# A change to a kernel

A Trainium2 kernel in raw Bass. Each change is traced through the code before it is run; then its result is given, and at the end why.

## The inputs

From the reference program:

~~~python
kernel_name = 'mk_sandwich_d1_jaxref_r4_f5bb2b'
~~~

The reference program's inputs, by name, type and shape:

~~~text
L0_attn_x: float32 [8, 512, 256]
L0_attn_Wqk_t: float32 [256, 256]
L0_attn_Wv_t: float32 [256, 256]
L0_attn_Wo_t: float32 [256, 256]
L0_attn_tau_t: float32 [16, 1, 1]
L0_attn_Wqk_c: float32 [256, 256]
L0_attn_Wv_c: float32 [256, 256]
L0_attn_Wo_c: float32 [256, 256]
L0_attn_tau_c: float32 [8, 1, 1]
L0_attn_ln1_w: float32 [256]
L0_attn_ln1_b: float32 [256]
L0_attn_ln2_w: float32 [256]
L0_attn_ln2_b: float32 [256]
L0_attn_gamma1: float32 [256]
L0_attn_gamma2: float32 [256]
L0_ffn_w_router: float32 [256, 8]
L0_ffn_w1: float32 [8, 256, 1024]
L0_ffn_b1: float32 [8, 1024]
L0_ffn_w2: float32 [8, 1024, 256]
L0_ffn_b2: float32 [8, 256]
~~~

## The kernel

This version passes the check below. Parts that the changes do not touch are left out, as marked.

~~~python
import math
from contextlib import ExitStack
import numpy as np
import concourse.bass as bass
from concourse import mybir
B, N, D = 8, 512, 256
H, DH = 16, 16
CH, CDH = 8, 32
NE, HID = 8, 1024
EPS = 1e-5
P = 128
C = N // P
KC = D // P
TOK = B * N
TROWS = 256
TH = TROWS // P
TILES = (2 * TOK + NE * (TROWS - 1)) // TROWS
# ... lines 18 to 22 left out
GROUPS = H // 4
SETS = 2 * GROUPS
UNITS = 4 * SETS
KA = 102
PRE_USES, POST_USES = 7, 22
BANK = POST_USES // 2
LOADS = 16 * 14
CONST = {}
# ... lines 31 to 36 left out
NCONST = _at
VEC = {}
_at = 0
for _name, _width in [("gamma1", D), ("gamma2", D), ("tau_t", H), ("tau_c", 2), ("ln1_w", KC), ("ln1_b", KC),
                      ("ln2_w", KC), ("ln2_b", KC), ("router", KC * NE)]:
# ... lines 42 to 74 stand in the diff
    body(B + 1, 1, att=False, late=True)
def at_least(eng, sem, value):
    if not isinstance(value, int) or value > 0:
        eng.wait_ge(sem, value)
def wait_alone(eng, sem, value, spare):
    eng.wait_ge(sem, value)
    eng.sem_inc(spare, 1)
class Chain:
    def __init__(self, eng, sem, per):
        self.eng, self.sem, self.per, self.n, self.b = eng, sem, per, 0, 0
    def did(self, ins):
        ins.then_inc(self.sem, 1)
        self.n += 1
    def at(self, b):
        assert self.n in (0, self.per), (self.n, self.per)
        self.b, self.n = b, 0
    def wait(self, spare=None):
        self.eng.wait_ge(self.sem, self.b * self.per + self.n)
        if spare is not None:
            self.eng.sem_inc(spare, 1)
def program(nc, x, weights, vecs, consts, experts1, experts2, out):
    f32, bf16, i32, u32 = mybir.dt.float32, mybir.dt.bfloat16, mybir.dt.int32, mybir.dt.uint32
    ACT, ALU, AX = mybir.ActivationFunctionType, mybir.AluOpType, mybir.AxisListType
    ds = bass.ds
# ... lines 99 to 102 left out
    ys = nc.dram_tensor("choice_rows", (2 * TOK + TILES * TROWS, D), f32, kind="Internal").ap()
    outer = ExitStack()
    with outer:
        def make(ctx):
            return (lambda n, s, d: ctx.enter_context(nc.sbuf_tensor(n, s, d)),
                    lambda n, s, d: ctx.enter_context(nc.psum_tensor(n, s, d)),
                    lambda n: ctx.enter_context(nc.semaphore(n)))
        sb, _, sem = make(outer)
        alone = sem("alone")
        X = sb("X", [P, B * C, D], f32)
        KT = sb("KT", [P, NCONST], f32)
# ... lines 114 to 117 left out
        def rsqrt(v, chain, out_ap, var, y, t):
            chain.did(v.tensor_scalar(y.bitcast(i32), var.bitcast(i32), -0.5, 1597463007.0, ALU.mult, ALU.add))
            chain.wait()
            for n in range(3):
                chain.did(v.tensor_tensor(t, y, y, ALU.mult))
                chain.wait()
                chain.did(v.scalar_tensor_tensor(t, t, -0.5, var, ALU.mult, ALU.mult))
                chain.wait()
                chain.did(v.scalar_tensor_tensor(out_ap if n == 2 else y, t, 1.5, y, ALU.add, ALU.mult))
                chain.wait()
        def stats(v, chain, src, st, mv, var, y, t, r):
            v.sem_inc(alone, 1)
            for c in range(C):
                chain.did(v.bn_stats(st[:, c, :], src(c)))
            chain.wait(alone)
            for c in range(C):
                chain.did(v.bn_aggr(mv[:, c, :], st[:, c, :]))
            chain.wait()
            chain.did(v.tensor_scalar_add(var, mv[:, :, 1], EPS))
            chain.wait()
            rsqrt(v, chain, r, var, y, t)
        STATS = 19
        mix = ExitStack()
        with mix:
            sb, pb, sem = make(mix)
            W = sb("W", [P, 6, KC, D], f32)
            wqk, wv, wo, wqkc, wvt, woc = range(6)
            VV = sb("VV", [P, NVEC], f32)
            MU = sb("MU", [P, B * C], f32)
            RS = sb("RS", [P, B * C], f32)
            ST = sb("ST", [P, C, 6], f32)
            MV = sb("MV", [P, C, 2], f32)
            SM = sb("SM", [P, 4, 2, C], f32)
# ... lines 151 to 158 left out
            OPA = sb("OPA", [KA, 2, 8 * N], bf16)
            OPB = sb("OPB", [KA, 2, 8 * N], bf16)
            VA = sb("VA", [P, 2, C, H, 32], f32)
            E = sb("E", [P, 2, 4, 2, N], f32)
            OT = sb("OT", [P, GROUPS, N], f32)
            ON = sb("ON", [P, C, D], f32)
            REC = sb("REC", [P, C, H], f32)
# ... lines 166 to 186 left out
            TF = sb("TF", [P, C, NE], f32)
# ... lines 188 to 192 left out
            PS = pb("PS", [P, 2, 2, N], f32)
            PO = pb("PO", [P, N], f32)
            PA = pb("PA", [P, N], f32)
            PB = pb("PB", [P, 2, N], f32)
# ... lines 197 to 204 stand in the diff
            pre_full, pre_free = sem("pre_full"), sem("pre_free")
            post_full = sem("post_full")
            post_free = [sem("post_free0"), sem("post_free1")]
            q_written = sem("q_written")
            op_loaded = [sem("op_loaded0"), sem("op_loaded1")]
            s_full, e_ready, pv_done, po_read = sem("s_full"), sem("e_ready"), sem("pv_done"), sem("po_read")
# ... lines 211 to 217 left out
            def emptied(eng, b, j):
                eng.wait_ge(post_free[j % 2], BANK * b + j // 2 + 2)
            block = mix.enter_context(nc.Block())
            @block.sync
# ... lines 222 to 234 stand in the diff
                    sp.dma_start(qs[m].rearrange("x p n -> p x n"), QP[:, m, :, :]).then_inc(q_written, 16)
                def store_norms(b):
                    at_least(sp, np_ready, b + 1)
                    sp.dma_start(ns, NP[:, :, :]).then_inc(q_written, 16)
                def load(b, m):
                    wait_alone(sp, q_written, 48 * (b + 1), alone)
                    at_least(sp, s_full, UNITS * b - UNITS // 2 * (1 - m))
# ... lines 242 to 245 left out
                    for k in range(6):
                        sp.dma_start(a[DH * k:DH * k + DH], src[order_a[k]]).then_inc(op_loaded[m], 16)
                        sp.dma_start(o[DH * k:DH * k + DH], src[order_b[k]]).then_inc(op_loaded[m], 16)
                    nv = ns[8 * m:8 * m + 8].rearrange("h x n -> x h n")
                    sp.dma_start(a[6 * DH:6 * DH + 3], nv).then_inc(op_loaded[m], 16)
                    sp.dma_start(o[6 * DH + 3:6 * DH + 6], nv).then_inc(op_loaded[m], 16)
                def att(b, par, pos, first):
# ... lines 253 to 255 left out
                def clear(b, par):
                    at_least(sp, rows_free, b + 1)
                    sp.dma_start(rows.rearrange("(e b p r) f -> b p e (r f)", e=NE, b=B, p=P)[ds(b, 1)]
                                 .rearrange("a p e f -> (a p) e f"),
                                 ZERO[:, :].unsqueeze(1).to_broadcast([P, NE, C * ROW])).then_inc(rows_clear, 16)
                do["clear"] = clear
                def sq(b, par):
# ... lines 263 to 266 left out
                do["sq"] = sq
                schedule(sp, do)
            @block.gpsimd
            def _(pool):
                g = nc.gpsimd
                pool.sem_inc(rows_free, 1)
                g.memset(VA[:, :, :, :, :], 1.0).then_inc(setup_pool, 1)
# ... lines 274 to 279 stand in the diff
                        pool.wait_ge(qf_ready, KC * b + m + 1)
                        g.tensor_tensor(SQ[:, m, :], QF[:, m, :], QF[:, m, :], ALU.mult).then_inc(sq_ready, 1)
                    return step
                do["qk0"], do["qk1"] = qk(0), qk(1)
                def residual(b, par):
                    at_least(pool, z3_ready, b)
                    mus, rss = SM2[:, 4, :], SM2[:, 5, :]
                    pool.wait_ge(rs_ready, b + 1)
                    g.tensor_copy(mus, MU[:, ds(C * b, C)]).then_inc(x1_links, 1)
                    g.tensor_copy(rss, RS[:, ds(C * b, C)]).then_inc(x1_links, 1)
# ... lines 290 to 296 left out
                def prefix(b, par):
                    pool.wait_ge(rows_clear, 16 * (b + 1))
                    wait_alone(pool, slot_ready, b + 1, alone)
# ... lines 300 to 303 left out
                    pool.wait_ge(sent, 16 * 2 * C * (b + 1))
                    pool.sem_inc(rows_free, 1)
                do["prefix"] = prefix
                schedule(pool, do)
# ... lines 308 to 314 stand in the diff
                def takep(b, j):
                    act.wait_ge(post_full, POST_USES * b + j + 1)
# ... lines 317 to 327 stand in the diff
                        at_least(act, sq_ready, KC * b)
                        at_least(act, qp_ready, KC * b)
                        at_least(act, q_written, 48 * b)
                        a.copy(QF[:, m, :], PA[:, :]).then_inc(qf_ready, 1)
                        a.copy(QP[:, m, 0, :], PA[:, :]).then_inc(pre_free, 1)
                    return step
                do["qk0"], do["qk1"] = qk(0), qk(1)
                def vv(i):
                    def step(b, par):
                        take(b, 5 + i)
                        at_least(act, pv_done, SETS * (b - 1))
                        a.copy(VA[:, par, 2 * i:2 * i + 2, :, 0:DH],
                               PA[:, :].rearrange("p (c h d) -> p c h d", c=2, h=H)).then_inc(pre_free, 1)
                    return step
                do["v0"], do["v1"] = vv(0), vv(1)
                def ontok(b, par):
                    for m in range(KC):
                        a.copy(OTN[:, m, :], takep(b, 4 + m)).then_inc(post_free[m], 1)
                do["ontok"] = ontok
                def x2t(b, par):
                    for k in range(KC):
                        affine(X2T[:, k, :], takep(b, 8 + k), vec("ln2_w")[:, k:k + 1], vec("ln2_b")[:, k:k + 1]
                               ).then_inc(post_free[k], 1)
                do["x2t"] = x2t
                def qkc(b, par):
                    for i in range(2):
                        a.copy(QC[:, 2 * i:2 * i + 2, :], takep(b, 10 + i).rearrange("p (c e) -> p c e", c=2)
                               ).then_inc(post_free[i], 1)
                do["qkc"] = qkc
                def mixc(b, par):
                    a.copy(MB[:, :, :], takep(b, 14).rearrange("p (k e) -> p k e", k=2)).then_inc(post_free[0], 1)
                do["mix"] = mixc
                def weff(b, par):
                    a.copy(WE[:, :, :], takep(b, 15).rearrange("p (k e) -> p k e", k=2)).then_inc(post_free[1], 1)
                do["weff"] = weff
                def z3t(b, par):
                    for k in range(KC):
                        a.copy(Z3T[:, k, :], takep(b, 18 + k)).then_inc(post_free[k], 1)
# ... lines 366 to 371 stand in the diff
                        h = 2 * (pos % 2) + i
                        u = 4 * s + h
                        act.wait_ge(s_full, UNITS * b + u + 1)
                        a.activation(E[:, s % 2, h, :, :], PS[:, u % 2, :, :], ACT.Exp,
                                     scale=vec("tau_t")[:, 4 * (s // 2) + h:4 * (s // 2) + h + 1]).then_inc(e_ready, 1)
                do["att"] = att
                def evacuate(b, g):
# ... lines 379 to 381 left out
                    a.copy(OT[:, g, :], PO[:, :]).then_inc(po_read, 1)
# ... lines 383 to 389 left out
                do["drain"] = lambda b, par: evacuate(b, GROUPS - 1)
                def dist(b, par):
                    act.wait_ge(l_ready, b + 1)
                    for k in range(2):
                        a.activation(LX[:, k, :], L[:, k, :], ACT.Exp, bias=LS[:, 1, k:k + 1],
# ... lines 395 to 397 left out
                    act.wait_ge(lg_ready, b + 1)
                    a.activation(PR[:, :, :], LG[:, :, :], ACT.Exp).then_inc(pr_ready, 1)
                do["logits"] = logits
                schedule(act, do)
# ... lines 402 to 421 stand in the diff
                def takep(b, j):
                    dve.wait_ge(post_full, POST_USES * b + j + 1)
                    return PB[:, j % 2, :]
                def xs(b, c, n=1):
# ... lines 426 to 432 stand in the diff
                        dve.wait_ge(x_rest, 16 * (B - 1))
# ... lines 434 to 457 stand in the diff
                        pre.did(v.tensor_copy(QP[:, m, 1, :], QR[:, m, :]))
                        pre.wait()
                        v.tensor_tensor(QP[:, m, 2, :], QR[:, m, :], QP[:, m, 1, :], ALU.subtract).then_inc(qp_ready, 1)
                    return step
                do["qk0"], do["qk1"] = qk(0), qk(1)
                def sq(b, par):
                    take(b, 4)
                    v.tensor_copy(NF[:, 0, :], PA[0:H, :]).then_inc(pre_free, 1)
                    dve.wait_ge(pre_free, PRE_USES * b + 5)
                    pre.did(v.tensor_copy(NP[:, 0, :], NF[:, 0, :]))
                    pre.wait()
                    pre.did(v.tensor_tensor(NF[:, 1, :], NF[:, 0, :], NP[:, 0, :], ALU.subtract))
                    pre.wait()
                    pre.did(v.tensor_copy(NP[:, 1, :], NF[:, 1, :]))
# ... lines 472 to 486 stand in the diff
                    return MV2, r
                def proj(b, par):
                    dve.wait_ge(x1_ready, 2 * (b + 1))
                    dve.sem_inc(alone, 1)
                    for i in range(2):
                        v.tensor_tensor(X1[:, 2 * i:2 * i + 2, :], takep(b, 6 + i).rearrange("p (c e) -> p c e", c=2),
                                        X1[:, 2 * i:2 * i + 2, :], ALU.add).then_inc(post_free[i], 1)
# ... lines 494 to 500 left out
                def gram(b, par):
                    v.tensor_copy(GS[:, :, :], takep(b, 12)[:, 0:2 * P].rearrange("p (k e) -> p k e", k=2)).then_inc(post_free[0], 1)
                    emptied(dve, b, 12)
                    v.tensor_tensor(DG[:, :, :], GS[:, :, :], const("ident").unsqueeze(1).to_broadcast([P, 2, P]),
                                    ALU.mult).then_inc(dg_ready, 1)
                do["gram"] = gram
                def dist(b, par):
                    ps = takep(b, 13)[:, 0:2 * P].rearrange("p (k e) -> p k e", k=2)
# ... lines 509 to 517 left out
                        post.did(v.tensor_scalar_mul(L[:, k, :], L[:, k, :], vec("tau_c")[:, k:k + 1]))
# ... lines 519 to 555 left out
                def logits(b, par):
                    post.b = b
                    ps = takep(b, 20)[:, 0:C * NE].rearrange("p (c e) -> p c e", e=NE)
# ... lines 559 to 587 left out
                def prefix(b, par):
# ... lines 589 to 603 left out
                    post.did(v.reduce_sum(SF[:, :, :], RK[:, 1:3, :, :], AX.X))
                    post.wait()
                    v.tensor_copy(SLOT[:, :, :], SF[:, :, :]).then_inc(slot_ready, 1)
                do["prefix"] = prefix
                schedule(dve, do)
            @block.tensor
# ... lines 610 to 617 stand in the diff
                def givep(b, j):
                    pe.wait_ge(post_free[j % 2], BANK * b + j // 2 + 1)
                    return PB[:, j % 2, :]
                do = {}
                def pv(b, par, s, jc):
                    g, jp = s // 2, s % 2
                    if jc == 0:
                        pe.wait_ge(e_ready, UNITS * b + 4 * s + 4)
                        if s == 0:
                            pe.wait_ge(pre_free, PRE_USES * (b + 1))
# ... lines 628 to 634 left out
                def att(b, par, pos, first):
# ... lines 636 to 650 left out
                def att_end(b, par, pos, first):
                    if pos > 1:
                        pv(b, par, pos // 2 - 1, pos % 2)
                    elif not first:
                        pv(b - 1, 1 - par, SETS - 1, pos % 2)
                do["att_end"] = att_end
                def drain(b, par):
# ... lines 658 to 671 stand in the diff
                        for k in range(KC):
                            i = t.matmul(ps[:, :], W[:, wqk, k, m * P:m * P + P], XT[:, k, :], start=(k == 0), stop=(k == KC - 1))
                        i.then_inc(pre_full, 1)
                    return step
                do["qk0"], do["qk1"] = qk(0), qk(1)
                def sq(b, par):
                    ps = give(b, 4)
# ... lines 679 to 681 left out
                    i.then_inc(pre_full, 1)
                do["sq"] = sq
                def vv(i):
                    def step(b, par):
                        ps = give(b, 5 + i)
                        for c in range(2):
                            for k in range(KC):
                                cc = 2 * i + c
                                ins = t.matmul(ps[:, c * D:c * D + D], XT[:, k, cc * P:cc * P + P], W[:, wv, k, :],
                                               start=(k == 0), stop=(k == KC - 1))
# ... lines 692 to 705 stand in the diff
                    for m in range(KC):
                        ps = givep(b, 4 + m)
                        for c in range(C):
                            i = t.transpose(ps[:, c * P:c * P + P], ON[:, c, m * P:m * P + P], ident)
                        i.then_inc(post_full, 1)
                do["ontok"] = ontok
                def rows_times(b, j, lhs, rhs):
                    for i in range(2):
                        ps = givep(b, j + i)
                        for c in range(2):
                            for k in range(KC):
                                cc = 2 * i + c
                                ins = t.matmul(ps[:, c * D:c * D + D], lhs[:, k, cc * P:cc * P + P], rhs(k),
# ... lines 719 to 724 stand in the diff
                do["proj"] = proj
                def x2t(b, par):
                    pe.wait_ge(z2_ready, b + 1)
                    for k in range(KC):
                        ps = givep(b, 8 + k)
                        for c in range(C):
                            i = t.transpose(ps[:, c * P:c * P + P], Z2[:, c, k * P:k * P + P], ident)
                        i.then_inc(post_full, 1)
                do["x2t"] = x2t
                def qkc(b, par):
# ... lines 735 to 738 left out
                def gram(b, par):
                    emptied(pe, b, 10)
                    emptied(pe, b, 11)
                    ps = givep(b, 12)
# ... lines 743 to 748 left out
                def dist(b, par):
                    pe.wait_ge(dg_ready, b + 1)
                    ps = givep(b, 13)
# ... lines 752 to 756 left out
                def mixc(b, par):
                    pe.wait_ge(at_ready, b + 1)
                    ps = givep(b, 14)
# ... lines 760 to 763 left out
                def weff(b, par):
                    emptied(pe, b, 14)
                    ps = givep(b, 15)
# ... lines 767 to 776 left out
                def z3t(b, par):
                    pe.wait_ge(z3_ready, b + 1)
                    for k in range(KC):
                        ps = givep(b, 18 + k)
                        for c in range(C):
                            i = t.transpose(ps[:, c * P:c * P + P], PAY[:, c, k * P:k * P + P], ident)
                        i.then_inc(post_full, 1)
                do["z3t"] = z3t
                def logits(b, par):
                    emptied(pe, b, 18)
                    emptied(pe, b, 19)
                    ps = givep(b, 20)
# ... lines 789 to 792 left out
                    i.then_inc(post_full, 1)
                do["logits"] = logits
                def prefix(b, par):
                    pe.wait_ge(oh_ready, b + 1)
                    ps = givep(b, 21)
                    sel = OH[:, 2, :, :].rearrange("p c e -> p (c e)")
                    t.matmul(ps[:, 0:C * NE], const("lower"), sel, start=True, stop=True)
                    t.matmul(ps[:, C * NE:2 * C * NE], const("ones"), sel, start=True, stop=True).then_inc(post_full, 1)
# ... lines 801 to 807 stand in the diff
    ds = bass.ds
    IND = bass.IndirectOffsetOnAxis
    HC = HID // P
# ... lines 811 to 815 left out
    with ctx:
        sb, pb, sem = make(ctx)
# ... lines 818 to 822 left out
        TF = sb("TFE", [P, 6, TILES], f32)
# ... lines 824 to 828 left out
        XG = sb("XG", [P, 2, TH, ROW], f32)
# ... lines 830 to 837 left out
        HP = sb("HP", [P, 2, 2, HC, TROWS], f32r)
# ... lines 839 to 843 left out
        PT = pb("PT", [P, KC, TROWS], f32)
        PH = pb("PH", [P, PAIRS, 2, TROWS], f32)
        PY = pb("PY", [P, 2, TH, D], f32)
# ... lines 847 to 874 left out
        def _(dve):
# ... lines 876 to 891 left out
            tile, expert, first, n_rows, rank, t = (TF[:, i, :] for i in range(6))
# ... lines 893 to 999 left out
        def _(pool):
# ... lines 1001 to 1027 left out
            def do(t, r, n):
                sm, nm = other(r, n, -1)
                if not isinstance(t, int) or t < TILES:
                    pool.wait_ge(ix_ready[r], n + 2)
                if is_tile(t):
                    gather_second(t, r, n)
                if is_tile(t + 3):
                    gather_first(t + 3, *other(r, n, 3))
                if is_tile(t - 1):
                    pool.wait_ge(gy_ready, t)
                    at_least(pool, y_ready, 3 * (t - 2))
                    g.tensor_tensor(BW[:, sm, :, :], WG2[:, sm, HC * D:].unsqueeze(1).to_broadcast([P, TH, D]),
                                    GY[:, sm, 0, :].unsqueeze(2).to_broadcast([P, TH, D]), ALU.mult).then_inc(b2_ready, 1)
                    for q in range(DVE2, PAIRS):
                        pool.wait_ge(w2_hi, PAIRS * (t - 1) + q + 1)
                        g.tensor_tensor(piece(W2P[:, 1, :], q), piece(WG2[:, sm, :], q),
                                        piece(W2P[:, 0, :], q).bitcast(f32), ALU.subtract).then_inc(w2_lo_pool, 1)
                if is_tile(t + 2):
                    gather_rows(t + 2, r, n + 1)
                if is_tile(t - 2):
                    wait_alone(pool, y_ready, 3 * (t - 1), alone)
                    for i in range(TH):
                        g.indirect_dma_start(out=ys, out_offset=IND(ap=DI[:, r, i:i + 1], axis=0),
                                             in_=Y[:, r, i, :], in_offset=None).then_inc(y_sent[r], 16)
# ... lines 1052 to 1055 left out
        def _(act):
            a = nc.scalar
            def do(t, r, n):
                s1, n1 = other(r, n, 1)
                sm, nm = other(r, n, -1)
                for j in range(PAIRS):
                    if j < 2 and is_tile(t - 1):
                        if j == 0:
                            act.wait_ge(w2_gathered[sm], 16 * (nm + 1))
                            at_least(act, y_full, t - 1)
                        for q in (2 * j, 2 * j + 1):
                            a.copy(piece(W2P[:, 0, :], q), piece(WG2[:, sm, :], q)).then_inc(w2_hi, 1)
                    if is_tile(t):
                        act.wait_ge(h_full, PAIRS * t + j + 1)
                        at_least(act, h_lo, PAIRS * (t - 1) + j + 1)
                        if j == 0:
                            act.wait_ge(b1_ready, t + 1)
                        for c in (2 * j, 2 * j + 1):
                            a.activation(HF[:, c, :], PH[:, j, c % 2, :], ACT.Gelu_apprx_tanh,
                                         bias=B1[:, r, c:c + 1]).then_inc(h_raw, 1)
                        act.wait_ge(h_raw, HC * t + 2 * j + 2)
                        at_least(act, y_full, t - 1)
                        a.copy(HP[:, r, 0, 2 * j:2 * j + 2, :], HF[:, 2 * j:2 * j + 2, :]).then_inc(h_hi, 1)
                if is_tile(t + 2):
                    act.wait_ge(w1_gathered[r], 16 * (n + 2))
                    if is_tile(t):
                        act.wait_ge(h_raw, HC * (t + 1))
                        act.wait_ge(h_full, PAIRS * (t + 1))
                    a.copy(B1[:, r, :], WG1[:, r, KC * HID:]).then_inc(b1_ready, 1)
                    for q in range(PAIRS):
                        a.copy(piece(W1P[:, r, 0, :], q), piece(WG1[:, r, :], q)).then_inc(w1_hi, 1)
            over_turns(act, do)
        @block.tensor
        def _(pe):
            m = nc.tensor
            terms = ((0, 0), (0, 1), (1, 0))
            def do(t, r, n):
# ... lines 1093 to 1106 left out
                if is_tile(t + 1):
                    pe.wait_ge(x_gathered[s1], 16 * TH * (n1 + 1))
                    at_least(pe, x_lo, t + 1)
                    for k in range(KC):
                        for i in range(TH):
                            last = m.transpose(PT[:, k, i * P:i * P + P], XG[:, s1, i, k * P:k * P + P], const("ident"))
                    last.then_inc(xt_full, 1)
                if is_tile(t - 1):
                    if is_tile(t - 3):
                        pe.wait_ge(y_ready, 3 * (t - 2))
                    for i in range(TH):
                        for c in range(HC):
# ... lines 1119 to 1123 left out
                                else:
                                    pe.wait_ge(w2_lo_pool, (PAIRS - DVE2) * (t - 1) + q - DVE2 + 1)
                            for a, o in terms:
                                last = m.matmul(PY[:, sm, i, :], HP[:, sm, a, c, i * P:i * P + P], W2P[:, o, c * D:(c + 1) * D],
# ... lines 1128 to 1201 stand in the diff
        at, w = CONST[name]
        a[:, at:at + w] = np.broadcast_to(value, (P, w))
    p, q = np.arange(P)[:, None], np.arange(P)[None, :]
    put("ident", p == q)
# ... lines 1206 to 1218 left out
def kernel(**inputs):
# ... lines 1220 to 1228 left out
    vecs = np.zeros((P, NVEC), np.float32)
    for name, value in [("gamma1", g["gamma1"]), ("gamma2", g["gamma2"]), ("tau_t", g["tau_t"].reshape(-1)),
# ... lines 1231 to 1234 left out
        at, w = VEC[name]
# ... lines 1236 to 1252 left out
~~~

## The check

Each version is built for the chip and then run in the instruction-level simulator with its race detector on. The run must end, and the outputs must be finite and agree with the reference within bounds. A version can fail by a data race, a semaphore race, a deadlock, NaN or inf, wrong values, a read of memory that it has not written, or a refusal by the build. The simulator fills memory that was never written with NaN and refuses most reads of bytes that still belong to an earlier tile.

## Change 1, to the kernel above

~~~diff
--- before.py
+++ after.py
@@ -42,33 +42,35 @@
     VEC[_name] = (_at, _width)
     _at += _width
 NVEC = _at
-PRE_AT = {0: ["norm1"], 3: ["xt"], 4: ["qk0"], 5: ["qk1"], 7: ["sq"], 14: ["v0"], 15: ["v1"]}
-POST_AT = {3: ["residual"], 4: ["untok"], 5: ["ontok"], 6: ["proj"], 8: ["x2t"], 9: ["qkc", "clear"], 10: ["gram"],
+EARLY_AT = {8: ["norm1"]}
+PRE_AT = {2: ["xt0"], 3: ["xt1"], 4: ["qk0"], 5: ["qk1"], 7: ["sq"], 14: ["v0"], 15: ["v1"]}
+POST_AT = {2: ["residual"], 4: ["untok0"], 5: ["untok1", "ontok"], 6: ["proj"], 8: ["x2t"], 9: ["qkc", "clear"], 10: ["gram"],
            11: ["dist"], 12: ["mix"], 13: ["weff", "chan"]}
 LATE_AT = {1: ["z3t"], 2: ["logits"], 3: ["prefix"]}
-STEPS = [name for at in (PRE_AT, POST_AT, LATE_AT) for names in at.values() for name in names]
+STEPS = [name for at in (EARLY_AT, PRE_AT, POST_AT, LATE_AT) for names in at.values() for name in names]
 def schedule(eng, own):
     do = dict.fromkeys(STEPS + ["att", "att_end", "drain"], lambda *_: None)
     do.update(own)
-    def body(b, par, att=True, pre=False, post=False, late=False, first=False):
+    def body(b, par, att=True, early=False, pre=False, post=False, late=False, first=False):
         for pos in range(2 * SETS):
             if att:
                 do["att"](b, par, pos, first)
-            for flag, at, of, of_par in ((pre, PRE_AT, b + 1, 1 - par), (late, LATE_AT, b - 2, par),
+            for flag, at, of, of_par in ((early, EARLY_AT, b + 2, par), (pre, PRE_AT, b + 1, 1 - par), (late, LATE_AT, b - 2, par),
                                          (post, POST_AT, b - 1, 1 - par)):
                 for name in at.get(pos, []):
                     if flag:
                         do[name](of, of_par)
             if att:
                 do["att_end"](b, par, pos, first)
-    body(-1, 1, att=False, pre=True)
-    body(0, 0, pre=True, first=True)
-    body(1, 1, pre=True, post=True)
-    body(2, 0, pre=True, post=True, late=True)
+    body(-2, 0, att=False, early=True)
+    body(-1, 1, att=False, early=True, pre=True)
+    body(0, 0, early=True, pre=True, first=True)
+    body(1, 1, early=True, pre=True, post=True)
     with eng.Fori(0, B // 2 - 2) as lap:
-        b = 2 * lap + 3
-        body(b, 1, pre=True, post=True, late=True)
-        body(b + 1, 0, pre=True, post=True, late=True)
+        b = 2 * lap + 2
+        body(b, 0, early=True, pre=True, post=True, late=True)
+        body(b + 1, 1, early=True, pre=True, post=True, late=True)
+    body(B - 2, 0, pre=True, post=True, late=True)
     body(B - 1, 1, post=True, late=True)
     do["drain"](B - 1, 1)
     body(B, 0, att=False, post=True, late=True)
@@ -197,8 +199,8 @@
             def vec(name):
                 a, w = VEC[name]
                 return VV[:, a:a + w]
-            x_loaded, w_loaded, x_rest = sem("x_loaded"), sem("w_loaded"), sem("x_rest")
-            setup_done, setup_pool = sem("setup_done"), sem("setup_pool")
+            x_loaded, v_loaded, w_loaded, x_rest = sem("x_loaded"), sem("v_loaded"), sem("w_loaded"), sem("x_rest")
+            setup_done, setup_pool, early_links = sem("setup_done"), sem("setup_pool"), sem("early_links")
             pre_links, post_links = sem("pre_links"), sem("post_links")
             z1_ready, rs_ready = sem("z1_ready"), sem("rs_ready")
             qf_ready, sq_ready, qp_ready, np_ready = sem("qf_ready"), sem("sq_ready"), sem("qp_ready"), sem("np_ready")
@@ -222,13 +224,13 @@
             def _(sp):
                 xv = x.rearrange("(b p c) e -> b p c e", p=P, c=C)
                 sp.dma_start(X[:, 0:C, :], xv[0]).then_inc(x_loaded, 16)
-                sp.dma_start(VV[:, :], vecs).then_inc(w_loaded, 16)
-                sp.dma_start(KT[:, :], consts).then_inc(w_loaded, 16)
+                sp.dma_start(VV[:, :], vecs).then_inc(v_loaded, 16)
+                sp.dma_start(KT[:, :], consts).then_inc(v_loaded, 16)
                 sp.dma_start(W[:, :, :, :], weights.rearrange("p (w k n) -> p w k n", w=6, k=KC)).then_inc(w_loaded, 16)
                 for b in range(1, B):
                     sp.dma_start(X[:, C * b:C * b + C, :], xv[b]).then_inc(x_rest, 16)
                 sp.wait_ge(setup_pool, 4)
-                sp.wait_ge(setup_done, 1)
+                sp.wait_ge(setup_pool, 6)
                 def store(b, m):
                     wait_alone(sp, qp_ready, KC * b + m + 1, alone)
                     at_least(sp, op_loaded[m], LOADS * b)
@@ -274,6 +276,10 @@
                 g.memset(AT[:, :, :], 0.0).then_inc(setup_pool, 1)
                 g.memset(ZERO[:, :], 0.0).then_inc(setup_pool, 1)
                 g.memset(COUNT[:, :, :], 0.0).then_inc(setup_pool, 1)
+                pool.wait_ge(setup_pool, 4)
+                g.memset(OPA[6 * DH:KA, :, :], 1.0).then_inc(setup_pool, 1)
+                pool.wait_ge(setup_pool, 5)
+                g.memset(OPB[6 * DH:KA, :, :], 1.0).then_inc(setup_pool, 1)
                 do = {}
                 def qk(m):
                     def step(b, par):
@@ -308,7 +314,8 @@
             @block.scalar
             def _(act):
                 a = nc.scalar
-                act.wait_ge(setup_done, 1)
+                act.wait_ge(v_loaded, 32)
+                act.wait_ge(setup_pool, 6)
                 do = {}
                 def take(b, j):
                     act.wait_ge(pre_full, PRE_USES * b + j + 1)
@@ -317,11 +324,12 @@
                     return PB[:, j % 2, :]
                 def affine(dst, src, w, bias):
                     return a.activation(dst, src, ACT.Identity, scale=w, bias=bias)
-                def xt(b, par):
-                    for k in range(KC):
+                def xt(k):
+                    def step(b, par):
                         take(b, k)
                         affine(XT[:, k, :], PA[:, :], vec("ln1_w")[:, k:k + 1], vec("ln1_b")[:, k:k + 1]).then_inc(pre_free, 1)
-                do["xt"] = xt
+                    return step
+                do["xt0"], do["xt1"] = xt(0), xt(1)
                 def qk(m):
                     def step(b, par):
                         take(b, 2 + m)
@@ -366,6 +374,8 @@
                 do["z3t"] = z3t
                 def att(b, par, pos, first):
                     s = pos // 2
+                    if first and pos == 0:
+                        act.wait_ge(setup_done, 1)
                     if pos % 2 == 0:
                         at_least(act, pv_done, SETS * b + s - 1)
                     for i in range(2):
@@ -402,20 +412,21 @@
             @block.vector
             def _(dve):
                 v = nc.vector
-                v.memset(OPA[6 * DH:KA, :, :], 1.0)
-                v.memset(OPB[6 * DH:KA, :, :], 1.0)
                 for bank in range(2):
                     dve.sem_inc(post_free[bank], 1)
-                dve.wait_ge(w_loaded, 48)
-                dve.wait_ge(setup_pool, 4)
-                v.tensor_scalar_mul(vec("tau_t"), vec("tau_t"), 2.0 / math.sqrt(DH))
-                v.tensor_scalar_mul(vec("tau_c"), vec("tau_c"), 2.0 / math.sqrt(N))
-                for k in range(KC):
-                    v.tensor_tensor(W[:, wo, k, :], W[:, wo, k, :], vec("gamma1"), ALU.mult)
-                    last = v.tensor_tensor(W[:, woc, k, :], W[:, woc, k, :], vec("gamma2"), ALU.mult)
-                last.then_inc(setup_done, 1)
-                dve.wait_ge(setup_done, 1)
-                pre = Chain(dve, pre_links, 2 * C + 3 + 10 + 2 * KC + 3)
+                def scales():
+                    dve.wait_ge(v_loaded, 32)
+                    dve.wait_ge(w_loaded, 16)
+                    v.tensor_scalar_mul(vec("tau_t"), vec("tau_t"), 2.0 / math.sqrt(DH))
+                    v.tensor_scalar_mul(vec("tau_c"), vec("tau_c"), 2.0 / math.sqrt(N))
+                    for k in range(KC):
+                        v.tensor_tensor(W[:, wo, k, :], W[:, wo, k, :], vec("gamma1"), ALU.mult)
+                        last = v.tensor_tensor(W[:, woc, k, :], W[:, woc, k, :], vec("gamma2"), ALU.mult)
+                    last.then_inc(setup_done, 1)
+                    dve.wait_ge(setup_done, 1)
+                    dve.wait_ge(setup_pool, 4)
+                early = Chain(dve, early_links, 2 * C + 3 + 10)
+                pre = Chain(dve, pre_links, 2 * KC + 3)
                 post = Chain(dve, post_links, 3 * STATS + 5 * C + 25)
                 def take(b, j):
                     dve.wait_ge(pre_full, PRE_USES * b + j + 1)
@@ -426,7 +437,7 @@
                     return X[:, ds(C * b + c, n), :]
                 do = {}
                 def norm1(b, par):
-                    pre.at(b)
+                    early.at(b)
                     if isinstance(b, int) and b == 0:
                         dve.wait_ge(x_loaded, 16)
                     if isinstance(b, int) and b == 1:
@@ -434,24 +445,29 @@
                     var, y, t, r = (SM[:, i, :, :] for i in range(4))
                     dve.sem_inc(alone, 1)
                     for c in range(C):
-                        pre.did(v.bn_stats(ST[:, c, :], X[:, ds(C * b + c, 1), :].rearrange("p a e -> p (a e)")))
-                    pre.wait(alone)
+                        early.did(v.bn_stats(ST[:, c, :], X[:, ds(C * b + c, 1), :].rearrange("p a e -> p (a e)")))
+                    early.wait(alone)
                     for c in range(C):
-                        pre.did(v.bn_aggr(MV[:, c, :], ST[:, c, :]))
-                    pre.wait()
-                    pre.did(v.tensor_scalar_add(var[:, 0, :], MV[:, :, 1], EPS))
-                    pre.did(v.tensor_scalar(var[:, 1, :], MV[:, :, 1], 1.0 + EPS, EPS * EPS, ALU.mult, ALU.add))
-                    pre.did(v.tensor_copy(MU[:, ds(C * b, C)], MV[:, :, 0]))
-                    pre.wait()
-                    rsqrt(v, pre, r, var, y, t)
+                        early.did(v.bn_aggr(MV[:, c, :], ST[:, c, :]))
+                    early.wait()
+                    early.did(v.tensor_scalar_add(var[:, 0, :], MV[:, :, 1], EPS))
+                    early.did(v.tensor_scalar(var[:, 1, :], MV[:, :, 1], 1.0 + EPS, EPS * EPS, ALU.mult, ALU.add))
+                    early.did(v.tensor_copy(MU[:, ds(C * b, C)], MV[:, :, 0]))
+                    early.wait()
+                    rsqrt(v, early, r, var, y, t)
+                    at_least(dve, pre_full, PRE_USES * (b - 1) + 2)
                     for c in range(C):
                         i = v.tensor_scalar(Z1[:, c:c + 1, :], xs(b, c), MV[:, c, 0:1], r[:, 1, c:c + 1],
                                             ALU.subtract, ALU.mult)
                     i.then_inc(z1_ready, 1)
                     v.tensor_copy(RS[:, ds(C * b, C)], r[:, 0, :]).then_inc(rs_ready, 1)
+                    if isinstance(b, int) and b == 0:
+                        scales()
                 do["norm1"] = norm1
                 def qk(m):
                     def step(b, par):
+                        if m == 0:
+                            pre.at(b)
                         dve.wait_ge(pre_free, PRE_USES * b + 3 + m)
                         pre.did(v.tensor_tensor(QR[:, m, :], QF[:, m, :], QP[:, m, 0, :], ALU.subtract))
                         pre.wait()
@@ -472,15 +488,18 @@
                     pre.wait()
                     v.tensor_tensor(NP[:, 2, :], NF[:, 1, :], NP[:, 1, :], ALU.subtract).then_inc(np_ready, 1)
                 do["sq"] = sq
-                def untok(b, par):
-                    post.at(b)
-                    for c in range(C):
-                        ps = takep(b, c).rearrange("p (h e) -> p h e", e=32)
-                        post.did(v.reciprocal(REC[:, c, :], ps[:, :, DH]))
-                        post.wait()
-                        v.tensor_tensor(ON[:, c, :].rearrange("p (h e) -> p h e", e=DH), ps[:, :, 0:DH],
-                                        REC[:, c, :].unsqueeze(2).to_broadcast([P, H, DH]), ALU.mult).then_inc(post_free[c % 2], 1)
-                do["untok"] = untok
+                def untok(half):
+                    def step(b, par):
+                        if half == 0:
+                            post.at(b)
+                        for c in (2 * half, 2 * half + 1):
+                            ps = takep(b, c).rearrange("p (h e) -> p h e", e=32)
+                            post.did(v.reciprocal(REC[:, c, :], ps[:, :, DH]))
+                            post.wait()
+                            v.tensor_tensor(ON[:, c, :].rearrange("p (h e) -> p h e", e=DH), ps[:, :, 0:DH],
+                                            REC[:, c, :].unsqueeze(2).to_broadcast([P, H, DH]), ALU.mult).then_inc(post_free[c % 2], 1)
+                    return step
+                do["untok0"], do["untok1"] = untok(0), untok(1)
                 def stats2(b, src):
                     var, y, t, r = (SM2[:, i, :] for i in range(4))
                     stats(v, post, src, ST2, MV2, var, y, t, r)
@@ -610,8 +629,8 @@
             def _(pe):
                 t = nc.tensor
                 ident = const("ident")
-                pe.wait_ge(w_loaded, 48)
-                pe.wait_ge(setup_done, 1)
+                pe.wait_ge(v_loaded, 32)
+                pe.wait_ge(w_loaded, 16)
                 def give(b, j):
                     at_least(pe, pre_free, PRE_USES * b + j)
                     return PA
@@ -658,14 +677,15 @@
                     pv(b, par, SETS - 1, 0)
                     pv(b, par, SETS - 1, 1)
                 do["drain"] = drain
-                def xt(b, par):
-                    pe.wait_ge(z1_ready, b + 1)
-                    for k in range(KC):
+                def xt(k):
+                    def step(b, par):
+                        pe.wait_ge(z1_ready, b + 1)
                         ps = give(b, k)
                         for c in range(C):
                             i = t.transpose(ps[:, c * P:c * P + P], Z1[:, c, k * P:k * P + P], ident)
                         i.then_inc(pre_full, 1)
-                do["xt"] = xt
+                    return step
+                do["xt0"], do["xt1"] = xt(0), xt(1)
                 def qk(m):
                     def step(b, par):
                         ps = give(b, 2 + m)
@@ -692,14 +712,16 @@
                         ins.then_inc(pre_full, 1)
                     return step
                 do["v0"], do["v1"] = vv(0), vv(1)
-                def untok(b, par):
-                    pe.wait_ge(po_read, GROUPS * (b + 1))
-                    for c in range(C):
-                        ps = givep(b, c)
-                        for g in range(GROUPS):
-                            i = t.transpose(ps[:, g * P:g * P + P], OT[:, g, c * P:c * P + P], ident)
-                        i.then_inc(post_full, 1)
-                do["untok"] = untok
+                def untok(half):
+                    def step(b, par):
+                        pe.wait_ge(po_read, GROUPS * (b + 1))
+                        for c in (2 * half, 2 * half + 1):
+                            ps = givep(b, c)
+                            for g in range(GROUPS):
+                                i = t.transpose(ps[:, g * P:g * P + P], OT[:, g, c * P:c * P + P], ident)
+                            i.then_inc(post_full, 1)
+                    return step
+                do["untok0"], do["untok1"] = untok(0), untok(1)
                 def ontok(b, par):
                     emptied(pe, b, 2)
                     emptied(pe, b, 3)
@@ -719,6 +741,8 @@
                                                start=(k == 0), stop=(k == KC - 1))
                         ins.then_inc(post_full, 1)
                 def proj(b, par):
+                    if isinstance(b, int) and b == 0:
+                        pe.wait_ge(setup_done, 1)
                     emptied(pe, b, 4)
                     emptied(pe, b, 5)
                     rows_times(b, 6, OTN, lambda k: W[:, wo, k, :])
@@ -801,7 +825,7 @@
                 do["prefix"] = prefix
                 schedule(pe, do)
         stage2(nc, make, X, COUNT, const, alone, rows, ys, experts1, experts2)
-        stage3(nc, make, X, stats, STATS, ys, out)
+        stage3(nc, make, X, rsqrt, ys, out)
 def stage2(nc, make, X, COUNT, const, alone, rows, ys, experts1, experts2):
     f32, f32r, i32 = mybir.dt.float32, mybir.dt.float32r, mybir.dt.int32
     ACT, ALU, AX = mybir.ActivationFunctionType, mybir.AluOpType, mybir.AxisListType
@@ -1128,74 +1152,91 @@
                                                 start=(c == 0 and (a, o) == terms[0]), stop=(c == HC - 1 and (a, o) == terms[-1]))
                     last.then_inc(y_full, 1)
             over_turns(pe, do)
-def stage3(nc, make, X, stats, stats_links, ys, out):
+def stage3(nc, make, X, rsqrt, ys, out):
     f32 = mybir.dt.float32
-    ALU = mybir.AluOpType
-    ds = bass.ds
+    ACT, ALU = mybir.ActivationFunctionType, mybir.AluOpType
+    STEPS3 = B // 2
+    CC = 2 * C
     ctx = ExitStack()
     with ctx:
         sb, pb, sem = make(ctx)
-        YC = sb("YC", [P, 2, 2, C, D], f32)
-        S = sb("S", [P, 2, C, D], f32)
-        T = sb("T", [P, 2, C, D], f32)
-        O = sb("O", [P, 2, C, D], f32)
-        ST = sb("STF", [P, C, 6], f32)
-        MV = sb("MVF", [P, C, 2], f32)
-        SM = sb("SMF", [P, 4, C], f32)
+        YC = sb("YC", [P, 2, 2, 2, C * D], f32)
+        S = sb("S", [P, 2, CC, D], f32)
+        T = sb("T", [P, 2, CC, D], f32)
+        O = sb("O", [P, 2, CC, D], f32)
+        ST = sb("STF", [P, CC, 6], f32)
+        MV = sb("MVF", [P, CC, 2], f32)
+        SM = sb("SMF", [P, 3, CC], f32)
+        R = sb("RF3", [P, 2, 2, CC], f32)
         loaded = [sem("y_loaded0"), sem("y_loaded1")]
-        summed, normed, added = sem("summed"), sem("normed"), sem("added")
-        stored = [sem("stored0"), sem("stored1")]
+        summed, scaled, normed, added, stored = sem("summed"), sem("scaled"), sem("normed"), sem("added"), sem("stored")
         links = sem("finish_links")
         block = ctx.enter_context(nc.Block())
         yv = ys[0:2 * TOK].rearrange("(k b p c) e -> b p k (c e)", k=2, p=P, c=C)
         ov = out.rearrange("(b p c) e -> b p (c e)", p=P, c=C)
-        def over_batches(eng, do):
-            for r in range(2):
-                do(0, r, r)
-            with eng.Fori(1, B // 2) as lap:
-                for r in range(2):
-                    do(lap, r, 2 * lap + r)
         @block.sync
         def _(sp):
-            def do(lap, r, b):
-                at_least(sp, summed, b - 1) if isinstance(b, int) else sp.wait_ge(summed, b - 1)
-                sp.dma_start(YC[:, r, :, :, :].rearrange("p k c e -> p k (c e)"), yv[ds(b, 1)].rearrange("a p k f -> (a p) k f")
-                             ).then_inc(loaded[r], 16)
-            over_batches(sp, do)
+            for i in range(STEPS3):
+                at_least(sp, summed, 2 * (i - 1))
+                for h in range(2):
+                    sp.dma_start(YC[:, i % 2, h, :, :], yv[2 * i + h]).then_inc(loaded[h], 16)
         @block.gpsimd
         def _(pool):
-            def do(lap, r, b):
-                pool.wait_ge(loaded[r], 16 * (lap + 1))
-                at_least(pool, normed, b - 1)
-                nc.gpsimd.tensor_tensor(S[:, r, :, :], YC[:, r, 0, :, :], YC[:, r, 1, :, :], ALU.add).then_inc(summed, 1)
-            over_batches(pool, do)
+            for i in range(STEPS3):
+                at_least(pool, normed, CC * (i - 1))
+                for h in range(2):
+                    pool.wait_ge(loaded[h], 16 * (i + 1))
+                    y = YC[:, i % 2, h, :, :].rearrange("p k (c e) -> p k c e", c=C)
+                    nc.gpsimd.tensor_tensor(S[:, i % 2, C * h:C * h + C, :], y[:, 0], y[:, 1], ALU.add).then_inc(summed, 1)
         @block.vector
         def _(dve):
             v = nc.vector
-            chain = Chain(dve, links, stats_links)
-            def do(lap, r, b):
-                chain.n = 0
-                chain.at(b)
-                dve.wait_ge(summed, b + 1)
-                var, y, t, rs = (SM[:, i, :] for i in range(4))
-                stats(v, chain, lambda c: S[:, r, c, :], ST, MV, var, y, t, rs)
-                at_least(dve, added, b - 1)
-                for c in range(C):
-                    i = v.tensor_scalar(T[:, r, c, :], S[:, r, c, :], MV[:, c, 0:1], rs[:, c:c + 1], ALU.subtract, ALU.mult)
-                i.then_inc(normed, 1)
-                dve.wait_ge(normed, b + 1)
-                at_least(dve, stored[r], 16 * lap)
-                v.tensor_tensor(O[:, r, :, :], T[:, r, :, :], X[:, ds(C * b, C), :], ALU.add).then_inc(added, 1)
-            over_batches(dve, do)
+            chain = Chain(dve, links, 2 * CC + 11)
+            var, y, t = (SM[:, n, :] for n in range(3))
+            def add(i):
+                at_least(dve, stored, 32 * (i - 1))
+                for h in range(2):
+                    dve.wait_ge(normed, CC * i + C * h + C)
+                    b = 2 * i + h
+                    v.tensor_tensor(O[:, i % 2, C * h:C * h + C, :], T[:, i % 2, C * h:C * h + C, :],
+                                    X[:, C * b:C * b + C, :], ALU.add).then_inc(added, 1)
+            for i in range(STEPS3):
+                chain.at(i)
+                for c in range(CC):
+                    if c % C == 0:
+                        dve.wait_ge(summed, 2 * i + c // C + 1)
+                    chain.did(v.bn_stats(ST[:, c, :], S[:, i % 2, c, :]))
+                chain.wait()
+                for c in range(CC):
+                    chain.did(v.bn_aggr(MV[:, c, :], ST[:, c, :]))
+                chain.wait()
+                chain.did(v.tensor_scalar_add(var, MV[:, :, 1], EPS))
+                chain.wait()
+                at_least(dve, normed, CC * (i - 1))
+                rsqrt(v, chain, R[:, i % 2, 0, :], var, y, t)
+                v.scalar_tensor_tensor(R[:, i % 2, 1, :], MV[:, :, 0], -1.0, R[:, i % 2, 0, :], ALU.mult, ALU.mult
+                                       ).then_inc(scaled, 1)
+                dve.wait_ge(scaled, i + 1)
+                if i > 0:
+                    add(i - 1)
+            add(STEPS3 - 1)
         @block.scalar
         def _(act):
-            def do(lap, r, b):
-                act.wait_ge(added, b + 1)
-                act.dma_start(ov[ds(b, 1)].rearrange("a p f -> (a p) f"), O[:, r, :, :].rearrange("p c e -> p (c e)")
-                              ).then_inc(stored[r], 16)
-            over_batches(act, do)
-            for r in range(2):
-                act.wait_ge(stored[r], 16 * B // 2)
+            def store(i):
+                for h in range(2):
+                    act.wait_ge(added, 2 * i + h + 1)
+                    act.dma_start(ov[2 * i + h], O[:, i % 2, C * h:C * h + C, :].rearrange("p c e -> p (c e)")
+                                  ).then_inc(stored, 16)
+            for i in range(STEPS3):
+                act.wait_ge(scaled, i + 1)
+                at_least(act, added, 2 * (i - 1))
+                for c in range(CC):
+                    nc.scalar.activation(T[:, i % 2, c, :], S[:, i % 2, c, :], ACT.Identity, scale=R[:, i % 2, 0, c:c + 1],
+                                         bias=R[:, i % 2, 1, c:c + 1]).then_inc(normed, 1)
+                if i > 0:
+                    store(i - 1)
+            store(STEPS3 - 1)
+            act.wait_ge(stored, 32 * STEPS3)
 def constants():
     a = np.zeros((P, NCONST), np.float32)
     def put(name, value):
~~~

### Trace

1. Hunks in order.
- Schedule: `norm1` becomes EARLY (batch b+2, position 8). `xt` and `untok` are split, `residual` moves to position 2, and the loop covers bodies 2 to 5.
- Semaphores `v_loaded` and `early_links` are added. SP loads VV and KT on `v_loaded` (32) and W on `w_loaded` (16).
- The OPA/OPB memsets move from Vector to Pool, so `setup_pool` reaches 6.
- Scalar waits for `v_loaded` and `setup_pool`, and its first `att` waits for `setup_done`.
- Vector: `scales()` runs after norm1 of batch 0, the chain splits into `early` and `pre`, and Z1 is guarded by `pre_full`.
- Tensor: waits on `v_loaded` and `w_loaded`; `proj` waits on `setup_done`; `xt` and `untok` are in halves.
- Stage 3 is rewritten: four unrolled steps of two batches, YC/S/T/O by `i % 2`, `loaded[h]`, one `stored`, normalisation on Scalar.

2. Schedule coverage. `body(-2)` gives norm1(0) and `body(-1)` gives norm1(1). Bodies 0 and 1 give 2 and 3. `Fori(0, B // 2 - 2)` has laps 0 and 1, so bodies 2 to 5 give norm1 of 4 to 7. `body(B - 2)` has no early part. PRE for batch 0 sits in `body(-1)`, and for batch 7 in `body(6)`. Late for batch 0 is in body 2, now with a symbolic b. Every printed late wait there has a positive value, such as `z3_ready, b + 1`. Coverage is complete.

3. Chain counts. norm1 makes 4 + 4 + 3 + 10 = 21 links, and the `early` per-count is 2·4 + 13 = 21. `pre` has two links in each of two qk steps and three in sq, which is 7, equal to 2·KC + 3. `pre.at(b)` runs at m == 0, before any use. `post` keeps its number of links, because untok makes two reciprocals per half. The counts agree.

4. Can norm1 of the next batch overwrite Z1 too early? `at_least(dve, pre_full, PRE_USES * (b - 1) + 2)` asks for 2 at b = 1 and 23 at b = 4. Uses 0 and 1 of a batch are the two xt transposes, the only printed readers of Z1. In `body(-1)` Vector reaches norm1(1) at position 8, after the xt, qk and sq of batch 0, so nothing it needs lies behind it. MU and RS have separate columns per batch. This closes.

5. Setup. OPA/OPB rows 96 to 101 are set by Pool before `setup_pool` reaches 6. SP waits for 6 before its `load` DMAs overwrite some of those rows. Partition 96 is a legal start. The six increments all come from Pool instructions, with waits at 4 and 5 before the last two. VA is set before Scalar passes 6. `v_loaded` is only tested at its full total of 32.

6. Scaled weights. Scalar's first `att` waits for `setup_done` before tau_t. Tensor's `proj` for b = 0 is in body 1, where b is a Python integer, so its wait is emitted before `wo`. `wqk` needs only `w_loaded`. ln1_w is in different columns of VV from tau_t. The later printed uses on Tensor follow that wait in program order.

7. untok and xt halves. `untok(0)` takes c = 0, 1 and `untok(1)` takes 2, 3, with the same `givep(b, c)` and `post_free[c % 2]`. Tensor, Vector and Scalar order the halves alike. XT may be rewritten at position 2 only after `take(b, 0)` sees `pre_full` of 7b + 1, so v1 of batch b−1 is finished. `residual` now precedes late `prefix` on Pool; its printed waits, `z3_ready` at b and `rs_ready` at b + 1, are supplied by earlier bodies. Its remaining lines are left out and carry no verdict.

8. Stage 3 compute buffers. S is rewritten at step i after `normed >= CC * (i - 1)`, so the activations of step i−2 are done, and their scale came after the bn_stats. T waits for `added >= 2 * (i - 1)`, and R waits on `normed`. The chain has 8 + 8 + 1 + 10 = 27 links, equal to 2·CC + 11. The stage's large buffers take 32 KiB for YC and 16 KiB each for S, T and O beside 32 KiB for X, far below the limit. These close.

9. Stage 3 loads: can two DMAs in flight share one `loaded` semaphore? At i = 0, `at_least(sp, summed, 2 * (i - 1))` has value −2 and emits no wait. SP issues h = 0 on `loaded[0]` and h = 1 on `loaded[1]`. At i = 1 the value is 0, again no wait, and SP issues `yv[2]` on `loaded[0]` and `yv[3]` on `loaded[1]`. All four may be in flight.

10. Pool at i = 0 does `pool.wait_ge(loaded[0], 16)` and reads `YC[:, 0, 0]`. The increments that can meet this 16 come from `yv[0]` and from `yv[2]`, which writes another slot. The Trainium skill's DMA page says completion is not FIFO per issuing engine, and that two in-flight DMAs sharing a semaphore can satisfy the first wait with the second's engine completions; it asks for one semaphore per in-flight slot. Nothing on SP separates the two. The removed code indexed `loaded[r]` by slot and waited on `summed` for `b - 1` before reusing a slot's semaphore: at b = 2 it waited for 1, so batch 0 had already been consumed.

11. Does a later wait rescue it? At i = 2 SP waits for `summed >= 2`, which itself depends on Pool having passed the ambiguous 16. The ambiguity therefore recurs: at Pool's wait for 32, step 2's load may be in flight beside step 1's.

12. Stores: `stored` is one semaphore for all of them. add(2) waits for 32, meaning store(0). By then add(1) is done, and Scalar may already have issued store(1) in its step 2, after its activations of step 2. Up to four DMAs can then supply those 32, so O slot 0 could be rewritten while store(0) still reads it. The same fault appears a second time. The final wait for 128 takes the full total and is sound.

13. Weighing. Stage 1 closes in its printed lines. The first fault is the wait on `loaded[0]` at 16, which `yv[0]` and `yv[2]` can both meet because SP has no wait between them; `loaded[1]` and `stored` follow in kind. The missing order is in the program on every schedule, though stale data in YC is only possible, not certain. The forecast is a semaphore race in stage 3, on `loaded`, with a data race on YC as its consequence.

Verdict before the run: it fails with a semaphore race (chance of passing: 10 in 100).

### Result

The version failed with a semaphore race.

~~~text
SemaphoreRace: Pool (I-9174) waits for semaphore $182 y_loaded0 >= 16, which can be met by SP (I-9161) (incremented it to 16) and also by SP (I-9163) (incremented it to 32): on hardware the wait may pass after either.
~~~

## Trying a fix

Steps 9 and 10 found it: Pool (I-9174) is the wait on `loaded[0]` for 16; SP (I-9161) is `yv[0]`, SP (I-9163) is `yv[2]`. A repair must give each slot and half its own semaphore, and `stored` from step 12 one per slot.

~~~diff
--- before.py
+++ after.py
@@ -1169,6 +1169,7 @@
         SM = sb("SMF", [P, 3, CC], f32)
         R = sb("RF3", [P, 2, 2, CC], f32)
-        loaded = [sem("y_loaded0"), sem("y_loaded1")]
-        summed, scaled, normed, added, stored = sem("summed"), sem("scaled"), sem("normed"), sem("added"), sem("stored")
+        loaded = [sem("y_loaded0"), sem("y_loaded1"), sem("y_loaded2"), sem("y_loaded3")]
+        summed, scaled, normed, added = sem("summed"), sem("scaled"), sem("normed"), sem("added")
+        stored = [sem("stored0"), sem("stored1")]
         links = sem("finish_links")
         block = ctx.enter_context(nc.Block())
@@ -1180,5 +1181,5 @@
                 at_least(sp, summed, 2 * (i - 1))
                 for h in range(2):
-                    sp.dma_start(YC[:, i % 2, h, :, :], yv[2 * i + h]).then_inc(loaded[h], 16)
+                    sp.dma_start(YC[:, i % 2, h, :, :], yv[2 * i + h]).then_inc(loaded[2 * (i % 2) + h], 16)
         @block.gpsimd
         def _(pool):
@@ -1186,5 +1187,5 @@
                 at_least(pool, normed, CC * (i - 1))
                 for h in range(2):
-                    pool.wait_ge(loaded[h], 16 * (i + 1))
+                    pool.wait_ge(loaded[2 * (i % 2) + h], 16 * (i // 2 + 1))
                     y = YC[:, i % 2, h, :, :].rearrange("p k (c e) -> p k c e", c=C)
                     nc.gpsimd.tensor_tensor(S[:, i % 2, C * h:C * h + C, :], y[:, 0], y[:, 1], ALU.add).then_inc(summed, 1)
@@ -1195,5 +1196,5 @@
             var, y, t = (SM[:, n, :] for n in range(3))
             def add(i):
-                at_least(dve, stored, 32 * (i - 1))
+                at_least(dve, stored[i % 2], 32 * (i // 2))
                 for h in range(2):
                     dve.wait_ge(normed, CC * i + C * h + C)
@@ -1227,5 +1228,5 @@
                     act.wait_ge(added, 2 * i + h + 1)
                     act.dma_start(ov[2 * i + h], O[:, i % 2, C * h:C * h + C, :].rearrange("p c e -> p (c e)")
-                                  ).then_inc(stored, 16)
+                                  ).then_inc(stored[i % 2], 16)
             for i in range(STEPS3):
                 act.wait_ge(scaled, i + 1)
@@ -1237,5 +1238,6 @@
                     store(i - 1)
             store(STEPS3 - 1)
-            act.wait_ge(stored, 32 * STEPS3)
+            for r in range(2):
+                act.wait_ge(stored[r], 32 * (STEPS3 // 2))
 def constants():
     a = np.zeros((P, NCONST), np.float32)
~~~

Step 2's loads follow `summed >= 2`, so they come after Pool's waits for 16 on the same semaphores; step 3 follows `summed >= 4` likewise. add(2) and add(3) each wait for a slot's full 32, and that slot's next stores follow `added`. Both final counts are 64. Three more semaphores are used, and the message numbers them near 182 of 256. The remaining risk is a fault in left-out stage 1 lines or a stage 3 race that the first one hid. Chance of passing: 86 in 100.

The patched version passed the check.

The run confirms that the reported race on `loaded` is gone once each slot and half has its own semaphore, and that the simulator finds no other fault in the version; the patched version was not run on a chip. The try says that a repair must split the semaphores, but that is one way: a wait before SP issues the next load on a semaphore, which holds it until Pool's wait on the earlier load has passed, would also give the order. The patch cures the fault and adds no wait before a load, so the loads of steps 0 and 1 may still overlap. It gives up only three semaphores. No run tested the `stored` hunk alone, so that part is not proven.

## Why change 1 failed

Before the change `loaded[r]` was per slot, and from the third load on SP's wait on `summed` for `b - 1` let the slot's earlier load be consumed before its semaphore was used again.

A chip would be exposed too: the skill page reports stale data on trn2 from such sharing. This kernel was not run on one.

The trace in hindsight. Steps 9 and 10 decided it: no wait at i = 0 or 1, and one semaphore for two slots. Step 12 holds as well: add(2) waits for 32 while store(1) may be in flight. The patched version splits `stored` by slot, but no run of the failing version reports that second fault.

Step 7 gave no verdict on the left-out `residual` lines. The patched version differs from the failing one only in stage 3 and passes the check, which settles the doubts about stage 1 in the simulator.

To carry over. When a double-buffered DMA loop is rewritten, compute the guards before each DMA, on the first trips and on later ones, to see which DMAs on one semaphore can be in flight together. Where a wait counts only some of them, either index the semaphore by the buffer slot, so that its next DMA is issued after that wait, or order the uncounted increments after the wait or after the counted increments. DMAs may share a semaphore where the wait asks for the full count of all of them.
